# A change to a kernel

A Trainium2 kernel in raw Bass. Each change is traced through the code before it is run; then its result is given, and at the end why.

## The inputs

From the reference program:

~~~python
kernel_name = 'mk_adaln_d4_jaxref_r8_fcd7f0'
~~~

The reference program's inputs, by name, type and shape:

~~~text
L0_attn_hidden_states: float32 [2, 1024, 128]
L0_attn_W_in: float32 [512, 128]
L0_attn_conv_w: float32 [256, 1, 4]
L0_attn_conv_b: float32 [256]
L0_attn_W_x: float32 [40, 256]
L0_attn_W_dt: float32 [256, 8]
L0_attn_b_dt: float32 [256]
L0_attn_W_out: float32 [128, 256]
L0_attn_A_log: float32 [256, 16]
L0_attn_D: float32 [256]
L0_ffn_w_gate: float32 [352, 128]
L0_ffn_w_up: float32 [352, 128]
L0_ffn_w_down: float32 [128, 352]
L0_c: float32 [2, 128]
L0_wmod: float32 [128, 768]
L1_attn_W_q: float32 [128, 128]
L1_attn_b_q: float32 [128]
L1_attn_W_k: float32 [128, 128]
L1_attn_b_k: float32 [128]
L1_attn_W_v: float32 [128, 128]
L1_attn_b_v: float32 [128]
L1_attn_W_o: float32 [128, 128]
L1_attn_b_o: float32 [128]
L1_ffn_weight: float32 [128, 128]
L1_ffn_aux_weight1: float32 [128, 128]
L1_ffn_aux_weight2: float32 [128, 128]
L1_ffn_bias: float32 [128]
L1_c: float32 [2, 128]
L1_wmod: float32 [128, 768]
L2_attn_w_qkv: float32 [128, 384]
L2_attn_w_out: float32 [128, 128]
L2_ffn_gate_w: float32 [8, 128]
L2_ffn_wi_gate: float32 [8, 512, 128]
L2_ffn_wi_up: float32 [8, 512, 128]
L2_ffn_wo: float32 [8, 128, 512]
L2_c: float32 [2, 128]
L2_wmod: float32 [128, 768]
L3_attn_Wq: float32 [128, 128]
L3_attn_Wk: float32 [128, 128]
L3_attn_Wv: float32 [128, 128]
L3_attn_Wo: float32 [128, 128]
L3_attn_lambda_q1: float32 [8]
L3_attn_lambda_k1: float32 [8]
L3_attn_lambda_q2: float32 [8]
L3_attn_lambda_k2: float32 [8]
L3_attn_ln_w: float32 [16]
L3_attn_ln_b: float32 [16]
L3_ffn_gate_w: float32 [128, 8]
L3_ffn_w1: float32 [8, 128, 512]
L3_ffn_w2: float32 [8, 512, 128]
L3_c: float32 [2, 128]
L3_wmod: float32 [128, 768]
~~~

## The kernel

This version passes the check below. Parts that the changes do not touch are left out, as marked.

~~~python
from contextlib import ExitStack
import numpy as np
import concourse.bass as bass
from concourse import mybir
ALU = mybir.AluOpType
ACT = mybir.ActivationFunctionType
F32 = mybir.dt.float32
BF16 = mybir.dt.bfloat16
U32 = mybir.dt.uint32
I32 = mybir.dt.int32
AX_X = mybir.AxisListType.X
P = 128
D = 128
B, S = 2, 1024
NTOK = B * S
NT = NTOK // P
TPB = S // P
CH = 512
NCH = NTOK // CH
TPC = CH // P
NL = 4
LN_EPS = 1e-5
DI, DS, DTR, KC = 256, 16, 8, 4
ET = DI // P
FI, FB = 352, 16
FKT = [128, 128, 96]
XB, HB = D // FB, FI // FB
FP4_MAGIC = 1.5 * 2.0 ** 22
FP4_DOWN = 1.0 - 2.0 ** -22
NH, DH = 16, 8
L1_EPS = 1e-6
L2_SCALE = DH ** -0.5
NEG = -1.0e30
H3, D3, E3 = 8, 8, 16
LAMBDA_INIT = 0.8 - 0.6 * float(np.exp(-0.3 * 12))
L3_SCORE = float(D3) ** -0.25
L3_EPS = 1e-8
NE, FE = 8, 512
FT = FE // P
CAPACITY = 320
NBLK = (2 * NTOK + NE * (P - 1)) // P
NBUF, QBUF = 3, 6
LEAD = 1.3
NOWHERE = 1 << 20
ROUND = 1.5 * 2.0 ** 23
class Engine:
    def __init__(self, e, sem):
        self.e, self.sem, self.n, self.seen = e, sem, 0, {}
    def wait(self, *after):
        for mark in after:
            if mark is None:
                continue
            if isinstance(mark, list):
                self.wait(*mark)
                continue
            sem, value, key = mark
            if self.seen.get(key, 0) < value:
                self.e.wait_ge(sem, value)
                self.seen[key] = value
    def mark(self, ins):
        self.n += 1
        ins.then_inc(self.sem, 1)
        return (self.sem, self.n, id(self.sem))
def build_program(nc, A, out):
    with ExitStack() as top:
        _program(nc, A, out, top)
def _program(nc, A, out, top):
    def sem(name):
        return top.enter_context(nc.semaphore(name))
    def sb(name, shape, dt=F32, ctx=top):
        return ctx.enter_context(nc.sbuf_tensor("sb_" + name, shape, dt))
    PE = Engine(nc.tensor, sem("pe_done"))
    DV = Engine(nc.vector, sem("dve_done"))
    AC = Engine(nc.scalar, sem("act_done"))
    GP = Engine(nc.gpsimd, sem("pool_done"))
    SP = Engine(nc.sync, sem("sp_unused"))
    pe, dv, ac, gp, sp = nc.tensor, nc.vector, nc.scalar, nc.gpsimd, nc.sync
    def load(group_sem, pairs, eng=sp):
        for dst, src in pairs:
            eng.dma_start(dst, src).then_inc(group_sem, 16)
        return (group_sem, 16 * len(pairs), id(group_sem))
    def everyone():
        return [(E.sem, E.n, id(E.sem)) for E in (PE, DV, AC, GP)]
    ps = top.enter_context(nc.psum_tensor("ps", [P, 8, CH], F32))
    x = sb("x", [P, NT, D])
    hT = sb("hT", [P, NTOK])
    xn = sb("xn", [P, NT, D])
    ident = sb("ident", [P, P])
    modF = sb("modF", [P, NL, 4, B])
    gate = sb("gate", [P, NL, 2, B, D])
# ... lines 91 to 103 left out
    m_ident = load(sem("ld_ident"), [(ident[:], A["ident"])])
    marks = {}
# ... lines 106 to 108 left out
    for grp in ("mod", "l0", "f0", "l1", "l2", "f2", "l3"):
        names = [n for n in w if n.split("_")[1] == grp]
        marks[grp] = load(sem("ld_" + grp), [(w[n][:], A[n]) for n in names])
    fill = sem("fill")
    sp.dma_start(A["moe_y"].rearrange("(b p) r -> p b r", p=P),
                 A["c_f2_zero"].unsqueeze(1).to_broadcast([P, 2 * NT, D])).then_inc(fill, 16)
    m_fill = (fill, 16, id(fill))
    with mod_ctx as ctx:
        silb = sb("silb", [P, NL, B, P], ctx=ctx)
        gsign = sb("gsign", [P, NL, 2, B, D], ctx=ctx)
        AC.wait(marks["mod"])
        m = AC.mark(ac.activation(silc[:], w["c_mod_c"][:], ACT.Silu))
        DV.wait(m)
        m = DV.mark(dv.tensor_copy(silb[:], silc[:].unsqueeze(3).to_broadcast([P, NL, B, P])))
        PE.wait(m, marks["mod"])
        for l in range(NL):
            for j, part in enumerate((0, 1, 3, 4)):
# ... lines 126 to 129 left out
        rows = [(l, g, b, part) for l in range(NL) for g, part in ((0, 2), (1, 5)) for b in range(B)]
# ... lines 131 to 149 left out
        m_mod0 = DV.mark(dv.tensor_scalar(mod0[:, 1], mod0[:, 1], 1.0, None, ALU.add))
# ... lines 151 to 157 left out
        m_gate = DV.mark(dv.scalar_tensor_tensor(g_flat, s_flat, -1.0, g_flat, ALU.add, ALU.mult))
    m_half = GP.mark(gp.memset(half[:], -0.5))
    def fence():
        for E in (PE, DV, AC, GP, SP):
            E.wait(everyone())
    def normalise(m_x):
        DV.wait(m_x)
        for t in range(NT):
            m = DV.mark(dv.bn_stats(stats[:, t, :], x[:, t, :]))
        DV.wait(m, everyone())
        for t in range(NT):
            m = DV.mark(dv.bn_aggr(meanvar[:, t, :], stats[:, t, :]))
        GP.wait(m, m_half)
        m = GP.mark(gp.tensor_scalar(rstd[:], meanvar[:, :, 1], LN_EPS, None, ALU.add))
        GP.wait(m)
        m = GP.mark(gp.tensor_tensor(rstd[:], rstd[:], half[:], ALU.pow))
        DV.wait(m)
        out = []
        for t in range(NT):
            out.append(DV.mark(dv.tensor_scalar(xn[:, t, :], x[:, t, :], meanvar[:, t, 0:1], rstd[:, t:t + 1],
                                                ALU.subtract, ALU.mult)))
        return out
    def modulated(l, part, m_x):
        m_n = normalise(m_x)
        out = []
        for c in range(NCH):
            PE.wait(m_n[c * TPC + TPC - 1], m_ident)
            if c < 2:
                PE.wait(everyone())
            for t in range(TPC):
                i = pe.transpose(ps[:, c, t * P:(t + 1) * P], xn[:, c * TPC + t, :], ident[:])
            m = PE.mark(i)
            AC.wait(m, m_mod)
            b = c * CH // S
            out.append(AC.mark(ac.activation(hT[:, c * CH:(c + 1) * CH], ps[:, c, :], ACT.Identity,
                                             scale=modF[:, l, part * 2 + 1, b:b + 1],
                                             bias=modF[:, l, part * 2, b:b + 1])))
        return out
    def layer0_mixer(m_x, ctx):
        m_h = modulated(0, 0, m_x)
        wi, wx, wdt, wo = w["w_l0_in"], w["w_l0_x"], w["w_l0_dt"], w["w_l0_out"]
        vec, alog = w["w_l0_vec"], w["w_l0_alog"]
        xp = sb("xp", [P, ET, B, KC - 1 + S], ctx=ctx)
        gz = sb("gz", [P, ET, NTOK], ctx=ctx)
        u = sb("u", [P, ET, NTOK], ctx=ctx)
# ... lines 203 to 210 left out
        sel = sb("sel", [3 * 2 * DS, 2 * DS, P], BF16, ctx=ctx)
        DV.wait(marks["l0"], m_gate)
        m = DV.mark(dv.memset(xp[:, :, :, 0:KC - 1], 0.0))
        m_sel = DV.mark(dv.tensor_copy(sel[:], w["c_l0_sel"][:].unsqueeze(2).to_broadcast([96, 2 * DS, P])))
        for b in range(B):
            m_wog = DV.mark(dv.tensor_tensor(wog[:, b], wo[:], gate[:, 0, 0, b, :].unsqueeze(1).to_broadcast([P, ET, D]),
                                             ALU.mult))
        AC.wait(marks["l0"])
        m = AC.mark(ac.activation(negA[:], alog[:], ACT.Exp))
        DV.wait(m, m_ident)
        m_negA = DV.mark(dv.tensor_scalar(negA[:], negA[:], -1.0, None, ALU.mult))
        for et in range(ET):
            m_skip = DV.mark(dv.tensor_scalar(skip[:, et, :], ident[:], vec[:, et, 6:7], None, ALU.mult))
        free = [None] * 8
        m_xz = {}
        k = 0
        PE.wait(marks["l0"])
        for e in range(2 * ET):
            for c in range(NCH):
# ... lines 230 to 260 left out
        for c in range(NCH):
# ... lines 262 to 266 left out
                          start=e == 0, stop=e == ET - 1)
            for e in range(ET):
                t = pe.matmul(ps[32:64, 2 + bank, :], wx[:, e, DTR:DTR + 2 * DS], u[:, e, c * CH:(c + 1) * CH],
                              start=e == 0, stop=e == ET - 1)
            m = PE.mark(t)
            DV.wait(m)
            m_dtr = DV.mark(dv.tensor_scalar(dtr[:, c * CH:(c + 1) * CH], ps[0:DTR, bank, :], 0.0, 1.0,
                                             ALU.max, ALU.min))
            free[bank] = DV.mark(dv.tensor_copy(bcr[:, c * CH:(c + 1) * CH], ps[32:64, 2 + bank, :]))
            PE.wait(m_dtr)
            for e in range(ET):
                bank2 = 4 + 2 * (c % 2) + e
                PE.wait(free[bank2])
# ... lines 280 to 301 left out
        DV.wait(m)
        m_dtu = DV.mark(dv.tensor_tensor(dtu[:], dt[:], u[:], ALU.mult))
        SL = 4
        dA = sb("dA", [P, SL, CH], ctx=ctx)
        hs = sb("hs", [P, SL, CH], ctx=ctx)
        gs = sb("gs", [P, SL, CH], ctx=ctx)
        cs = sb("cs", [P, 2, S], ctx=ctx)
        NHF = S // CH
        NB_ = 3
        steps = [(b, n, e, hf) for b in range(B) for n in range(DS) for e in range(ET) for hf in range(NHF)]
        per_b = len(steps) // B
        m_b, m_dA, m_in, m_scan, m_gs, m_acc, m_cs = {}, {}, {}, {}, {}, {}, {}
        m_c = [free[3]]
        m_y0 = {}
        m_out = []
        def c_rows(k, hf):
            b, n = divmod(k, DS)
            PE.wait(m_sel, m_p, m_c[0])
            m = PE.mark(pe.matmul(ps[:, 3, :], sel[:, DS + n, :], bc3[:, b * S + hf * CH:b * S + (hf + 1) * CH],
                                  start=True, stop=True))
            AC.wait(m, m_gs.get((k - 1) * ET * NHF - 1))
            m_c[0] = m_cs[k, hf] = AC.mark(ac.activation(cs[:, k % 2, hf * CH:(hf + 1) * CH], ps[:, 3, :], ACT.Copy))
        def b_row(q):
            b, n, e, hf = steps[q]
            PE.wait(m_sel, m_p, m_scan.get(q - NB_), free[q % NB_])
            m_b[q] = PE.mark(pe.matmul(ps[:, q % NB_, :], sel[:, n, :], bc3[:, b * S + hf * CH:b * S + (hf + 1) * CH],
                                       start=True, stop=True))
        def decay(q):
            b, n, e, hf = steps[q]
            t0 = b * S + hf * CH
            AC.wait(m_dtu, m_negA, m_scan.get(q - SL))
            m_dA[q] = AC.mark(ac.activation(dA[:, q % SL, :], dt[:, e, t0:t0 + CH], ACT.Exp, scale=negA[:, e, n:n + 1]))
        def inputs_(q):
            b, n, e, hf = steps[q]
            t0 = b * S + hf * CH
            DV.wait(m_b[q], m_dtu)
            m_in[q] = DV.mark(dv.tensor_tensor(ps[:, q % NB_, :], dtu[:, e, t0:t0 + CH], ps[:, q % NB_, :], ALU.mult))
        def scan(q):
            b, n, e, hf = steps[q]
            DV.wait(m_in[q], m_dA[q], m_gs.get(q - SL), m_scan.get(q - 1) if hf else None)
            init = hs[:, (q - 1) % SL, CH - 1:CH] if hf else 0.0
            m_scan[q] = DV.mark(dv.tensor_tensor_scan(hs[:, q % SL, :], dA[:, q % SL, :], ps[:, q % NB_, :], init,
                                                      ALU.mult, ALU.add))
        def times_c(q):
            b, n, e, hf = steps[q]
            k = b * DS + n
            GP.wait(m_scan[q], m_cs[k, hf], m_acc.get(q - SL))
            m_gs[q] = GP.mark(gp.tensor_tensor(gs[:, q % SL, :], hs[:, q % SL, :], cs[:, k % 2, hf * CH:(hf + 1) * CH],
                                               ALU.mult))
        def accumulate(q):
            b, n, e, hf = steps[q]
            PE.wait(m_gs[q])
            m_acc[q] = PE.mark(pe.matmul(ps[:, 4 + e * NHF + hf, :], ident[:], gs[:, q % SL, :], start=False,
                                         stop=n == DS - 1))
        def y_start(b):
            PE.wait(m_skip, m_u[0, b], m_u[1, b], m_y0.get(b - 1), free[4], free[5], free[6], free[7])
            for e in range(ET):
                for hf in range(NHF):
                    t0 = b * S + hf * CH
                    pe.matmul(ps[:, 4 + e * NHF + hf, :], skip[:, e, :], u[:, e, t0:t0 + CH], start=True, stop=False)
        def y_take(b):
            for e in range(ET):
                DV.wait(m_acc[(b + 1) * per_b - 1])
                m_y0[b] = DV.mark(dv.tensor_scalar(
                    u[:, e, b * S:(b + 1) * S], ps[:, 4 + e * NHF:4 + (e + 1) * NHF, :].rearrange("p a n -> p (a n)"),
                    0.0, 1.0, ALU.max, ALU.min))
        def y_out(b):
            for e in range(ET):
                dst = u[:, e, b * S:(b + 1) * S]
                DV.wait(m_y0[b], m_gz)
                m = DV.mark(dv.tensor_tensor(dst, dst, gz[:, e, b * S:(b + 1) * S], ALU.mult))
                DV.wait(m)
                m_y = DV.mark(dv.tensor_scalar(dst, dst, 0.0, 1.0, ALU.max, ALU.min))
            for hf in range(NHF):
                PE.wait(m_y, m_wog, m_c[0])
                for t in range(TPC):
                    t0 = b * S + hf * CH + t * P
                    for e in range(ET):
                        i = pe.matmul(ps[:, 3, t * P:(t + 1) * P], u[:, e, t0:t0 + P], wog[:, b, e, :],
                                      start=e == 0, stop=e == ET - 1)
                m = PE.mark(i)
                xs = x[:, b * TPB + hf * TPC:b * TPB + (hf + 1) * TPC, :]
                DV.wait(m)
                m_c[0] = DV.mark(dv.tensor_tensor(xs, xs, ps[:, 3, :].rearrange("p (t d) -> p t d", t=TPC), ALU.add))
                m_out.append(m_c[0])
        NQ, LAG = len(steps), 3
# ... lines 388 to 409 left out
                    b = (q - LAG) // per_b
                    y_take(b)
                    if b + 1 < B:
                        y_start(b + 1)
                    y_out(b)
        return m_out
    def fp4(src, dst, rows, nb, tmp, small, m):
        n = nb * FB
        sc, rs = small[0:rows, 0, 0:nb], small[0:rows, 1, 0:nb]
        v, e = tmp[0:rows, 0, 0:n], tmp[0:rows, 1, 0:n]
        blk = lambda a: a.rearrange("p (k i) -> p k i", i=FB)
        wide = lambda a: a.unsqueeze(2).to_broadcast([rows, nb, FB])
        DV.wait(m)
        m = DV.mark(dv.tensor_reduce(sc, blk(src), AX_X, ALU.max, apply_absolute_value=True))
        DV.wait(m)
        m = DV.mark(dv.tensor_scalar(sc, sc, 1.0 / 6.0, 1e-12, ALU.mult, ALU.max))
        DV.wait(m)
        m = DV.mark(dv.reciprocal(rs, sc))
        DV.wait(m)
        m = DV.mark(dv.tensor_scalar(rs, rs, FP4_DOWN, None, ALU.mult))
        DV.wait(m)
        m = DV.mark(dv.tensor_tensor(blk(v), blk(src), wide(rs), ALU.mult))
        DV.wait(m)
        m = DV.mark(dv.tensor_scalar(e.bitcast(U32), v.bitcast(U32), 0x7F800000, None, ALU.bitwise_and))
        DV.wait(m)
        m = DV.mark(dv.tensor_scalar(e, e, 1.0, FP4_MAGIC, ALU.max, ALU.mult))
        DV.wait(m)
        m = DV.mark(dv.tensor_tensor(v, v, e, ALU.add))
        DV.wait(m)
        m = DV.mark(dv.tensor_tensor(v, v, e, ALU.subtract))
        DV.wait(m)
        return DV.mark(dv.tensor_tensor(blk(dst), blk(v), wide(sc), ALU.mult))
    def layer0_ffn(m_x, ctx):
        wgu, wdn = w["w_f0_gu"], w["w_f0_dn"]
        G = 4
        tmp = sb("f0_tmp", [P, 2, G * FI], ctx=ctx)
        small = sb("f0_small", [P, 2, G * HB], ctx=ctx)
        wq = sb("f0_wq", [P, 6, D], ctx=ctx)
        wguT = sb("f0_wguT", [P, 2, FI], ctx=ctx)
        wdq = sb("f0_wdq", [P, FI], ctx=ctx)
        wdT = sb("f0_wdT", [P, B, 3, D], ctx=ctx)
        hm = sb("f0_hm", [P, NT, D], ctx=ctx)
        xqT = sb("f0_xqT", [P, 2, P], ctx=ctx)
        sg = sb("f0_sg", [P, 2, FI], ctx=ctx)
        hh = sb("f0_hh", [P, 2, G, FI], ctx=ctx)
        hqT = sb("f0_hqT", [P, 2, 3, P], ctx=ctx)
        m_w = marks["f0"]
        for k in range(6):
            r = FKT[k % 3]
            m_w = fp4(wgu[0:r, k, :], wq[0:r, k, :], r, XB, tmp, small, m_w)
        PE.wait(everyone(), m_w, m_ident)
        for k in range(6):
            r = FKT[k % 3]
            i = pe.transpose(ps[:, k // 3, (k % 3) * P:(k % 3) * P + r], wq[0:r, k, :], ident[0:r, 0:r])
        m = PE.mark(i)
        DV.wait(m)
        m_gu = DV.mark(dv.tensor_copy(wguT[:], ps[:, 0:2, 0:FI]))
        m_w = fp4(wdn[:], wdq[:], P, HB, tmp, small, m_w)
        PE.wait(m_w)
        for k in range(3):
            i = pe.transpose(ps[0:FKT[k], 2, k * P:(k + 1) * P], wdq[:, k * P:k * P + FKT[k]], ident[:])
        m = PE.mark(i)
        DV.wait(m, m_gate)
        for b in range(B):
            for k in range(3):
                r = FKT[k]
                m_dn = DV.mark(dv.tensor_tensor(wdT[0:r, b, k, :], ps[0:r, 2, k * P:(k + 1) * P], gate[0:r, 0, 1, b, :],
                                                ALU.mult))
        m_n = normalise(m_x)
        m_q = []
        for g in range(NT // G):
            b = g * G // TPB
            hg = hm[:, g * G:(g + 1) * G, :]
            DV.wait(m_n[g * G + G - 1], m_mod0)
            bc = lambda k: mod0[:, k, b, :].unsqueeze(1).to_broadcast([P, G, D])
            m = DV.mark(dv.tensor_tensor(hg, xn[:, g * G:(g + 1) * G, :], bc(1), ALU.mult))
            DV.wait(m)
            m = DV.mark(dv.tensor_tensor(hg, hg, bc(0), ALU.add))
            flat = hg.rearrange("p t d -> p (t d)")
            m_q.append(fp4(flat, flat, P, G * XB, tmp, small, m))
        m_out = []
        free = {}
        m_xq, m_gu2, m_hh = {}, {}, {}
        for g in range(NT // G):
            for j in range(G):
                t = g * G + j
                PE.wait(m_q[g], m_xq.get(t - 1))
                m = PE.mark(pe.transpose(ps[:, 0, 0:P], hm[:, t, :], ident[:]))
                AC.wait(m, m_gu2.get(t - 2))
                m_xq[t] = AC.mark(ac.activation(xqT[:, t % 2, :], ps[:, 0, 0:P], ACT.Copy))
                PE.wait(m_xq[t], m_gu, m_hh.get(t - 1))
                pe.matmul(ps[:, 1, 0:FI], xqT[:, t % 2, :], wguT[:, 0, :], start=True, stop=True)
                m_gu2[t] = PE.mark(pe.matmul(ps[:, 2, 0:FI], xqT[:, t % 2, :], wguT[:, 1, :], start=True, stop=True))
                AC.wait(m_gu2[t], m_hh.get(t - 2))
                m = AC.mark(ac.activation(sg[:, t % 2, :], ps[:, 1, 0:FI], ACT.Silu))
                DV.wait(m, free.get(("hh", g - 2)))
                m_hh[t] = DV.mark(dv.tensor_tensor(hh[:, g % 2, j, :], sg[:, t % 2, :], ps[:, 2, 0:FI], ALU.mult))
            hf = hh[:, g % 2].rearrange("p t n -> p (t n)")
            m_hq = fp4(hf, hf, P, G * HB, tmp, small, m_hh[g * G + G - 1])
            PE.wait(free.get("down"))
            for j in range(G):
                t = g * G + j
                PE.wait(m_hq, free.get(("tp", t - 1)))
                for k in range(3):
                    i = pe.transpose(ps[0:FKT[k], 3, k * P:(k + 1) * P], hh[:, g % 2, j, k * P:k * P + FKT[k]], ident[:])
                m = PE.mark(i)
                free["hh", g] = m
                AC.wait(m, free.get(("dn", t - 2)))
                AC.mark(ac.activation(hqT[:, t % 2, 0:2, :], ps[:, 3, 0:2 * P].rearrange("p (k n) -> p k n", k=2), ACT.Copy))
                m = AC.mark(ac.activation(hqT[0:FKT[2], t % 2, 2, :], ps[0:FKT[2], 3, 2 * P:3 * P], ACT.Copy))
                free["tp", t] = m
                PE.wait(m, m_dn)
                for k in range(3):
                    i = pe.matmul(ps[:, 4, j * P:(j + 1) * P], hqT[0:FKT[k], t % 2, k, :],
                                  wdT[0:FKT[k], t // TPB, k, :], start=k == 0, stop=k == 2)
                free["dn", t] = m = PE.mark(i)
            xs = x[:, g * G:(g + 1) * G, :]
            DV.wait(m)
            free["down"] = DV.mark(dv.tensor_tensor(xs, xs, ps[:, 4, :].rearrange("p (t d) -> p t d", t=G), ALU.add))
            m_out.append(free["down"])
        return m_out
    def layer1_mixer(m_x, ctx):
        m_h = modulated(1, 0, m_x)
        wq, wkv, wo = w["w_l1_q"], w["w_l1_kv"], w["w_l1_o"]
        brow, bq = w["w_l1_rows"], w["w_l1_bq"]
        decc, decr, blk = w["c_l1_decc"], w["c_l1_decr"], w["c_l1_blk"]
# ... lines 536 to 545 left out
        eps = sb("l1_eps", [P, 1], ctx=ctx)
        DV.wait(marks["l1"], m_gate)
        m_1 = [DV.mark(dv.memset(ones[:], 1.0)), DV.mark(dv.memset(v[:, :, D:D + 1], 1.0)),
               DV.mark(dv.memset(eps[:], L1_EPS))]
# ... lines 550 to 553 left out
        for c in range(NCH):
            PE.wait(m_h[c], marks["l1"], everyone() if c == 0 else None)
            m = PE.mark(pe.matmul(ps[:, 4 + c, :], wq[:], hT[:, c * CH:(c + 1) * CH], start=True, stop=True))
            AC.wait(m, marks["l1"])
            m = AC.mark(ac.activation(qf[:, c * CH:(c + 1) * CH], ps[:, 4 + c, :], ACT.Relu, bias=bq[:, 0:1]))
            GP.wait(m, marks["l1"])
            o = c * CH % S
            m_qf.append(GP.mark(gp.tensor_tensor(qf[:, c * CH:(c + 1) * CH], qf[:, c * CH:(c + 1) * CH],
                                                 decr[:, o:o + CH], ALU.mult)))
        free = {}
        m_kv = {}
        for t in range(NT):
            bank = t % 4
            PE.wait(free.get(bank), m_1)
            pe.matmul(ps[:, bank, 0:2 * D], hT[:, t * P:(t + 1) * P], wkv[:], start=True, stop=False)
            m = PE.mark(pe.matmul(ps[:, bank, 0:2 * D], ones[:], brow[0:1, 0:2 * D], start=False, stop=True))
# ... lines 570 to 601 left out
        m_out = []
        for c in range(NCH):
            b = c * CH // S
            PE.wait(m_o[c], m_w, m)
            for j in range(TPC):
                t = c * TPC + j
# ... lines 608 to 614 left out
    def layer1_ffn(m_x, ctx):
# ... lines 616 to 619 left out
        th = sb("l1_th", [P, NT, D], ctx=ctx)
        PE.wait(everyone())
        m = PE.mark(pe.matmul(ps[:, 4, 0:D], wf[:, 1, :], wf[:, 0, :], start=True, stop=True))
        DV.wait(m)
# ... lines 624 to 628 left out
        m_w = DV.mark(dv.tensor_copy(w123[:], ps[:, 4, 0:D]))
        m_h = modulated(1, 1, m_x)
        m_out = []
        for c in range(NCH):
            b = c * CH // S
            PE.wait(m_h[c], m_w, m_1)
            for j in range(TPC):
                t = c * TPC + j
# ... lines 637 to 647 left out
    def layer2_mixer(m_x, ctx):
# ... lines 649 to 652 left out
        R = 9 * DH
        HG = 4
# ... lines 655 to 661 left out
        VR = DH + 1
# ... lines 663 to 679 left out
        free = {}
# ... lines 681 to 697 left out
        def split(u, i):
            c, j = units[u]
            cs_ = slice(c * CH, (c + 1) * CH)
            AC.wait(m_raw[u])
            m_p[j, c] = m = AC.mark(ac.activation(parts[:, j, i, cs_], raw[j][:, cs_], ACT.Copy))
            if i < 2:
                E_, e_ = (GP, gp) if j == 0 else (DV, dv)
                E_.wait(m)
                m_raw[u] = E_.mark(e_.tensor_tensor(raw[j][:, cs_], raw[j][:, cs_], parts[:, j, i, cs_], ALU.subtract))
# ... lines 707 to 722 left out
        NSET = B * NH // HG
# ... lines 724 to 726 left out
        def spill_parts(b):
            SP.wait([m_p[j, c] for j in range(2) for c in range(b * 2, b * 2 + 2)])
            for j in range(2):
                for d in range(3):
                    sp.dma_start(spill[j, :, d, :, b * S:(b + 1) * S], parts[:, j, d, b * S:(b + 1) * S]).then_inc(sp_sem[b], 16)
            m_spill[b] = (sp_sem[b], 96, id(sp_sem[b]))
# ... lines 733 to 813 left out
                def products(e, kt, width):
                    PE.wait(m_ex[e], bank_free[ob])
                    for g in range(HG):
                        v0 = ((b * TPB + kt) * NH + h0 + g) * VR
                        tt = pe.matmul(ps[32 * g:32 * g + 32, ob, CH - width:CH], v[:, v0:v0 + 32],
                                       pT[:, e % 2, g, 0:width], start=kt == 0, stop=kt == n_kt - 1,
                                       skip_group_check=True)
                    m_pv[e] = PE.mark(tt)
# ... lines 822 to 851 left out
                def back(m_copy=m_copy, ob=ob, t0=b * TPB + qc * TPC, h0=h0):
                    PE.wait(m_copy)
                    for t in range(TPC):
                        tt = pe.transpose(ps[:, ob, t * P:(t + 1) * P], oT[:, 0, t * P:(t + 1) * P], ident[:])
                    m_oT[0] = m = PE.mark(tt)
                    DV.wait(m)
                    src = ps[:, ob, :].rearrange("p (t g r) -> p t g r", t=TPC, g=HG)[:, :, :, 0:DH + 1]
                    bank_free[ob] = DV.mark(dv.tensor_copy(o[:, t0:t0 + TPC, h0:h0 + HG, :], src))
                to_tokens.append(back)
            m_s2[s] = m_pv[e]
        MAX_COST = HG * (sum((t + 1) * P for t in range(TPB)) + 100 * (TPB + TPB // 2))
        OUT_COST = sum(4 * ((qc + 1) * CH - max(qc * CH, kt * P)) for qc in range(S // CH) for kt in range((qc + 1) * TPC))
# ... lines 864 to 899 left out
        return project(m, m_w, wog, x_of=None)
    def project(m_on, m_w, wog, x_of=None):
# ... lines 902 to 919 left out
    def layer3_mixer(m_x, ctx):
        m_h = modulated(3, 0, m_x)
        wqkv, wo, vec, lamv, rope = w["w_l3_qkv"], w["w_l3_o"], w["w_l3_vec"], w["w_l3_lam"], w["c_l3_rope"]
        NQ = 2 * H3
# ... lines 924 to 927 left out
        sc = sb("l3_sc", [P, NT, 2, H3, H3], ctx=ctx)
# ... lines 929 to 934 left out
        hf = sb("l3_hf", [P, NT * H3], ctx=ctx)
# ... lines 936 to 949 left out
        free = {}
# ... lines 951 to 982 left out
        wide = stf.unsqueeze(2).to_broadcast([P, NT * 2 * H3, H3])
# ... lines 984 to 1044 left out
        wide = lambda a_: a_.unsqueeze(2).to_broadcast([P, NT, NE])
# ... lines 1046 to 1073 left out
        m_w = DV.mark(dv.tensor_tensor(top8[:, :, 0:2], top8[:, :, 0:2], s1[:].unsqueeze(2).to_broadcast([P, NT, 2]),
                                       ALU.mult))
# ... lines 1076 to 1084 left out
        blk = sb(tag + "_blk", [P, 4, NE], ctx=ctx)
# ... lines 1086 to 1098 left out
        flat = ohb[:].rearrange("p k t e -> p (k t e)")
# ... lines 1100 to 1153 left out
    def slot_tables(ctx, tag, slot, m_slot, top8, m_w, at_off):
        blk = sb(tag + "_sblk", [P, 2, NT], ctx=ctx)
# ... lines 1156 to 1160 left out
        tmp = sb(tag + "_tmp", [P, NBLK], ctx=ctx)
# ... lines 1162 to 1173 left out
        HT = NT // 2
# ... lines 1175 to 1209 left out
    def experts(m_x, ctx, l, tag, gw, w_in, w_up, w_out, func, capacity, m_weights):
        m_h = modulated(l, 1, m_x)
        h_rows, ysum = A["moe_h"], A["moe_y"]
        rows = sb(tag + "_rows", [P, 2, NT, D], ctx=ctx)
# ... lines 1214 to 1218 left out
        oh, top8, m_oh, m_w = softmax_top2(gw, ctx, tag, m_h)
# ... lines 1220 to 1231 left out
        tok, row, wt, m_tok, m_row, m_wt = slot_tables(ctx, tag, slot, m_slot, top8, m_w,
                                                              (rows[:, 1], xn))
        GP.wait(m_tok, m_row, m_fill, (put, 16 * NCH, id(put)))
        PE.wait(m_weights, m_owner, everyone())
        AC.wait(everyone())
        DV.wait(everyone())
        s_in = [sem(f"{tag}_in{j}") for j in range(QBUF)]
        s_out = [sem(f"{tag}_out{j}") for j in range(NBUF)]
        s_tr, s_x, s_up, s_act, s_gated, s_ht, s_hc, s_dn, s_y = (
            sem(f"{tag}_{n}") for n in ("tr", "x", "up", "act", "gated", "ht", "hc", "dn", "y"))
        def past(e, sem_, i, k, back=0):
            if not isinstance(i, int) or k - back >= 0:
                e.wait_ge(sem_, i * QBUF + (k - back + 1))
        def past_dma(e, sems, i, k, back=0):
            if not isinstance(i, int) or k - back >= 0:
                n = len(sems)
                e.wait_ge(sems[(k - back) % n], (i * (QBUF // n) + ((k - back) // n + 1)) * 16)
        def fetch(k):
            past(gp, s_tr, 0, k, QBUF)
            gp.indirect_dma_start(in_q[:, k % QBUF, :], None, h_rows,
                                  bass.IndirectOffsetOnAxis(ap=tok[:, k:k + 1], axis=0)).then_inc(s_in[k % QBUF], 16)
        def transpose_in(i, k):
            past_dma(pe, s_in, i, k)
            past(pe, s_x, i, k, 1)
            pe.transpose(ps[:, 6, 0:P], in_q[:, k % QBUF, 0:D], ident[:]).then_inc(s_tr, 1)
        def copy_in(i, k):
            past(ac, s_tr, i, k)
            past(ac, s_up, i, k, NBUF)
            ac.activation(xT[:, k % NBUF, :], ps[:, 6, 0:P], ACT.Copy).then_inc(s_x, 1)
        def up(i, k):
            e = pe.value_load(owner[0:1, bass.ds(i * QBUF + k, 1)], min_val=0, max_val=NE - 1)
            past(pe, s_x, i, k)
            past(pe, s_gated, i, k, 2)
            bank = 2 * (k % 2)
            m = pe.matmul(ps[:, bank, :], xT[:, k % NBUF, :], w_in[:, bass.ds(e, 1), :], start=True, stop=True)
            if w_up is not None:
                m = pe.matmul(ps[:, bank + 1, :], xT[:, k % NBUF, :], w_up[:, bass.ds(e, 1), :], start=True, stop=True)
            m.then_inc(s_up, 1)
        def act(i, k):
            past(ac, s_up, i, k)
            past(ac, s_ht, i, k, NBUF)
            ac.activation(hid[:, k % NBUF, :], ps[:, 2 * (k % 2), :], func).then_inc(s_act if w_up is not None else s_gated, 1)
        def gated(i, k):
            past(dv, s_act, i, k)
            dv.tensor_tensor(hid[:, k % NBUF, :], hid[:, k % NBUF, :], ps[:, 2 * (k % 2) + 1, :],
                             ALU.mult).then_inc(s_gated, 1)
        def transpose_hid(i, k):
            past(pe, s_gated, i, k)
            past(pe, s_hc, i, k, 1)
            for f in range(FT):
                m = pe.transpose(ps[:, 4, f * P:(f + 1) * P], hid[:, k % NBUF, f * P:(f + 1) * P], ident[:])
            m.then_inc(s_ht, 1)
        def copy_hid(i, k):
            e, eng = (ac, AC) if w_up is not None else (dv, DV)
            past(e, s_ht, i, k)
            past(e, s_dn, i, k, NBUF)
            if w_up is not None:
                m = ac.activation(hidT[:, k % NBUF, :], ps[:, 4, :], ACT.Copy)
            else:
                m = dv.tensor_copy(hidT[:, k % NBUF, :], ps[:, 4, :])
            m.then_inc(s_hc, 1)
        def down(i, k):
            e = pe.value_load(owner[0:1, bass.ds(i * QBUF + k, 1)], min_val=0, max_val=NE - 1)
            past(pe, s_hc, i, k)
            past(pe, s_y, i, k, 1)
            for f in range(FT):
                m = pe.matmul(ps[:, 7, 0:D], hidT[:, k % NBUF, f * P:(f + 1) * P],
                              w_out[:, bass.ds(e, 1), f, :], start=f == 0, stop=f == FT - 1)
            m.then_inc(s_dn, 1)
        def weigh(i, k):
            past(dv, s_dn, i, k)
            past_dma(dv, s_out, i, k, NBUF)
            dv.tensor_scalar(yb[:, k % NBUF, :], ps[:, 7, 0:D], wt[:, bass.ds(i * QBUF + k, 1)], None,
                             ALU.mult).then_inc(s_y, 1)
        def scatter(k):
            past(gp, s_y, 0, k)
            gp.indirect_dma_start(ysum, bass.IndirectOffsetOnAxis(ap=row[:, k:k + 1], axis=0),
                                  yb[:, k % NBUF, :], None, bounds_check=2 * NTOK - 1, oob_is_err=False
                                  ).then_inc(s_out[k % NBUF], 16)
        def blocks(e, parts):
            leads = [lead for _, lead in parts]
            first, last = QBUF, NBLK - max(leads)
            turns = (last - first) // QBUF
            def step(i, s):
                for part, lead in parts:
                    if not isinstance(i, int) or 0 <= s + lead < NBLK:
                        part(i, s + lead)
# ... lines 1319 to 1356 left out
    def layer2_ffn(m_x, ctx):
        return experts(m_x, ctx, 2, "f2", w["w_f2_gw"], w["w_f2_in"], w["w_f2_up"], w["w_f2_out"], ACT.Silu, CAPACITY,
                       [marks["f2i"], marks["f2o"]])
    def layer3_ffn(m_x, ctx):
        return experts(m_x, ctx, 3, "f3", w["w_l3_gw"], w["w_f3_in"], None, w["w_f3_out"], ACT.Gelu, None, marks["f3"])
    fence()
    m = m_x
    stages = [layer0_mixer, layer0_ffn, layer1_mixer, layer1_ffn, layer2_mixer, layer2_ffn, layer3_mixer, layer3_ffn]
    last_ctx = ExitStack()
    for i, stage in enumerate(stages[:STAGES]):
        for at, grp, names in ((1, "f2i", ("w_f2_in", "w_f2_up")), (5, "f2c", ("c_f2_iota", "c_f2_ids", "c_f2_block")), (5, "f2o", ("w_f2_out",)),
                               (5, "f3", ("w_f3_in", "w_f3_out"))):
            if i == at:
                for name in names:
                    w[name] = sb("s" + name, list(A[name].shape), ctx=last_ctx)
                marks[grp] = load(sem("ld_" + grp), [(w[n][:], A[n]) for n in names])
        with ExitStack() as ctx:
            m = stage(m, ctx)
        fence()
    st = sem("store")
    SP.wait(m, list(marks.values()))
    sp.dma_start(out.rearrange("(t p) d -> p t d", p=P), x[:]).then_inc(st, 16)
    sp.wait_ge(st, 16)
    last_ctx.close()
STAGES = 8
def laid_out(inp):
    f = np.float32
    bf = mybir.dt.np(BF16)
    T = lambda a: np.ascontiguousarray(np.asarray(a).T)
# ... lines 1386 to 1400 left out
    out["c_l0_sel"] = np.tile(np.eye(2 * DS), (3, 1)).astype(bf)
    out["c_l0_iota"] = np.tile(np.arange(NE, dtype=f), (P, 1))
# ... lines 1403 to 1416 left out
    out["c_l1_decr"] = np.tile(dec, (P, 1))
# ... lines 1418 to 1420 left out
    wq, wk, wv = np.split(inp["L2_attn_w_qkv"], 3, 1)
# ... lines 1422 to 1428 left out
    out["c_l2_rope"] = np.ascontiguousarray(np.stack([np.tile(np.concatenate([cos, cos]), (NH, 1)),
                                                      np.tile(np.concatenate([-sin, sin]), (NH, 1))], 1))
# ... lines 1431 to 1442 left out
    out["c_f2_iota"] = np.tile(np.arange(P, dtype=f), (P, 1))
    out["c_f2_zero"] = np.zeros((P, D), f)
    W = {n: inp["L3_attn_" + n] for n in ("Wq", "Wk", "Wv")}
# ... lines 1446 to 1448 left out
    out["w_l3_vec"] = np.tile(np.stack([inp["L3_attn_ln_w"], inp["L3_attn_ln_b"]])[None], (P, 1, 1))
    out["w_l3_lam"] = np.tile(np.stack([np.stack([inp["L3_attn_lambda_q1"], inp["L3_attn_lambda_q2"]]),
# ... lines 1451 to 1453 left out
    sign = np.tile(np.array([-1.0, 1.0], f), D3 // 2)
# ... lines 1455 to 1460 left out
def scratch(nc, A):
    for name, shape, dt in (("spill", (2, NH, 3, DH, NTOK), BF16), ("moe_h", (NTOK, D), F32),
                            ("moe_y", (2 * NTOK, D), F32)):
        A[name] = nc.dram_tensor(name, shape, dt, kind="Internal").ap()
def kernel(**inputs):
    import concourse.bacc as bacc
    from concourse.bass_utils import run_bass_kernel_spmd
    arrays = {n: np.ascontiguousarray(a) for n, a in laid_out({k: np.asarray(v) for k, v in inputs.items()}).items()}
    nc = bacc.Bacc("TRN2", target_bir_lowering=False, num_devices=1)
    A = {n: nc.dram_tensor(n, a.shape, mybir.dt.from_np(a.dtype), kind="ExternalInput").ap() for n, a in arrays.items()}
    scratch(nc, A)
    out = nc.dram_tensor("out", (NTOK, D), F32, kind="ExternalOutput").ap()
    build_program(nc, A, out)
    r = run_bass_kernel_spmd(nc, [arrays], core_ids=[0])
    return r.results[0]["out"].reshape(B, S, D)
~~~

## The check

Each version is built for the chip and then run in the instruction-level simulator with its race detector on. The run must end, and the outputs must be finite and agree with the reference within bounds. A version can fail by a data race, a semaphore race, a deadlock, NaN or inf, wrong values, a read of memory that it has not written, or a refusal by the build. The simulator fills memory that was never written with NaN and refuses most reads of bytes that still belong to an earlier tile.

## Change 1, to the kernel above

~~~diff
--- before.py
+++ after.py
@@ -193,6 +193,67 @@
                                              scale=modF[:, l, part * 2 + 1, b:b + 1],
                                              bias=modF[:, l, part * 2, b:b + 1])))
         return out
+    scratch_free = {}
+    def fp4_steps(src, dst, rows, nb, tmp, small, m):
+        n = nb * FB
+        sc, rs = small[0:rows, 0, 0:nb], small[0:rows, 1, 0:nb]
+        v, e = tmp[0:rows, 0, 0:n], tmp[0:rows, 1, 0:n]
+        blk = lambda a: a.rearrange("p (k i) -> p k i", i=FB)
+        wide = lambda a: a.unsqueeze(2).to_broadcast([rows, nb, FB])
+        steps = (
+            lambda: dv.tensor_reduce(sc, blk(src), AX_X, ALU.max, apply_absolute_value=True),
+            lambda: dv.tensor_scalar(sc, sc, 1.0 / 6.0, 1e-12, ALU.mult, ALU.max),
+            lambda: dv.reciprocal(rs, sc),
+            lambda: dv.tensor_scalar(rs, rs, FP4_DOWN, None, ALU.mult),
+            lambda: dv.tensor_tensor(blk(v), blk(src), wide(rs), ALU.mult),
+            lambda: dv.tensor_scalar(e.bitcast(U32), v.bitcast(U32), 0x7F800000, None, ALU.bitwise_and),
+            lambda: dv.tensor_scalar(e, e, 1.0, FP4_MAGIC, ALU.max, ALU.mult),
+            lambda: dv.tensor_tensor(v, v, e, ALU.add),
+            lambda: dv.tensor_tensor(v, v, e, ALU.subtract),
+            lambda: dv.tensor_tensor(blk(dst), blk(v), wide(sc), ALU.mult))
+        DV.wait(scratch_free.get(tmp.name))
+        for step in steps:
+            DV.wait(m)
+            m = scratch_free[tmp.name] = DV.mark(step())
+            yield m
+    def ffn0_weights(ctx):
+        wgu, wdn = w["w_f0_gu"], w["w_f0_dn"]
+        tmp = sb("f0w_tmp", [P, 2, FI], ctx=ctx)
+        small = sb("f0w_small", [P, 2, HB], ctx=ctx)
+        wq, wdq = wgu, wdn
+        got = {"guT": sb("f0_wguT", [P, 2, FI], ctx=ctx), "dT": sb("f0_wdT", [P, B, 3, D], ctx=ctx)}
+        def steps():
+            m_w = marks["f0"]
+            for k in range(6):
+                r = FKT[k % 3]
+                for m_w in fp4_steps(wgu[0:r, k, :], wq[0:r, k, :], r, XB, tmp, small, m_w):
+                    yield
+            got["m_q"] = m_w
+            for m_w in fp4_steps(wdn[:], wdq[:], P, HB, tmp, small, m_w):
+                yield
+            got["m_dq"] = m_w
+        got["steps"] = steps()
+        def transposed():
+            for _ in got["steps"]:
+                pass
+            PE.wait(everyone(), got["m_q"], got["m_dq"], m_ident)
+            for k in range(6):
+                r = FKT[k % 3]
+                i = pe.transpose(ps[:, 5 + k // 3, (k % 3) * P:(k % 3) * P + r], wq[0:r, k, :], ident[0:r, 0:r])
+            m = PE.mark(i)
+            DV.wait(m)
+            got["m_gu"] = DV.mark(dv.tensor_copy(got["guT"][:], ps[:, 5:7, 0:FI]))
+            for k in range(3):
+                i = pe.transpose(ps[0:FKT[k], 7, k * P:(k + 1) * P], wdq[:, k * P:k * P + FKT[k]], ident[:])
+            m = PE.mark(i)
+            DV.wait(m, m_gate)
+            for b in range(B):
+                for k in range(3):
+                    r = FKT[k]
+                    got["m_dn"] = DV.mark(dv.tensor_tensor(got["dT"][0:r, b, k, :], ps[0:r, 7, k * P:(k + 1) * P],
+                                                           gate[0:r, 0, 1, b, :], ALU.mult))
+        got["transposed"] = transposed
+        return got
     def layer0_mixer(m_x, ctx):
         m_h = modulated(0, 0, m_x)
         wi, wx, wdt, wo = w["w_l0_in"], w["w_l0_x"], w["w_l0_dt"], w["w_l0_out"]
@@ -270,6 +331,8 @@
                               start=e == 0, stop=e == ET - 1)
             m = PE.mark(t)
             DV.wait(m)
+            for _ in range(18):
+                next(f0w["steps"], None)
             m_dtr = DV.mark(dv.tensor_scalar(dtr[:, c * CH:(c + 1) * CH], ps[0:DTR, bank, :], 0.0, 1.0,
                                              ALU.max, ALU.min))
             free[bank] = DV.mark(dv.tensor_copy(bcr[:, c * CH:(c + 1) * CH], ps[32:64, 2 + bank, :]))
@@ -305,7 +368,7 @@
         dA = sb("dA", [P, SL, CH], ctx=ctx)
         hs = sb("hs", [P, SL, CH], ctx=ctx)
         gs = sb("gs", [P, SL, CH], ctx=ctx)
-        cs = sb("cs", [P, 2, S], ctx=ctx)
+        cs = xp[:].rearrange("p e b n -> p (e b n)")[:, 0:2 * S].rearrange("p (z n) -> p z n", z=2)
         NHF = S // CH
         NB_ = 3
         steps = [(b, n, e, hf) for b in range(B) for n in range(DS) for e in range(ET) for hf in range(NHF)]
@@ -413,120 +476,108 @@
                         y_start(b + 1)
                     y_out(b)
         return m_out
-    def fp4(src, dst, rows, nb, tmp, small, m):
-        n = nb * FB
-        sc, rs = small[0:rows, 0, 0:nb], small[0:rows, 1, 0:nb]
-        v, e = tmp[0:rows, 0, 0:n], tmp[0:rows, 1, 0:n]
-        blk = lambda a: a.rearrange("p (k i) -> p k i", i=FB)
-        wide = lambda a: a.unsqueeze(2).to_broadcast([rows, nb, FB])
-        DV.wait(m)
-        m = DV.mark(dv.tensor_reduce(sc, blk(src), AX_X, ALU.max, apply_absolute_value=True))
-        DV.wait(m)
-        m = DV.mark(dv.tensor_scalar(sc, sc, 1.0 / 6.0, 1e-12, ALU.mult, ALU.max))
-        DV.wait(m)
-        m = DV.mark(dv.reciprocal(rs, sc))
-        DV.wait(m)
-        m = DV.mark(dv.tensor_scalar(rs, rs, FP4_DOWN, None, ALU.mult))
-        DV.wait(m)
-        m = DV.mark(dv.tensor_tensor(blk(v), blk(src), wide(rs), ALU.mult))
-        DV.wait(m)
-        m = DV.mark(dv.tensor_scalar(e.bitcast(U32), v.bitcast(U32), 0x7F800000, None, ALU.bitwise_and))
-        DV.wait(m)
-        m = DV.mark(dv.tensor_scalar(e, e, 1.0, FP4_MAGIC, ALU.max, ALU.mult))
-        DV.wait(m)
-        m = DV.mark(dv.tensor_tensor(v, v, e, ALU.add))
-        DV.wait(m)
-        m = DV.mark(dv.tensor_tensor(v, v, e, ALU.subtract))
-        DV.wait(m)
-        return DV.mark(dv.tensor_tensor(blk(dst), blk(v), wide(sc), ALU.mult))
     def layer0_ffn(m_x, ctx):
-        wgu, wdn = w["w_f0_gu"], w["w_f0_dn"]
         G = 4
         tmp = sb("f0_tmp", [P, 2, G * FI], ctx=ctx)
         small = sb("f0_small", [P, 2, G * HB], ctx=ctx)
-        wq = sb("f0_wq", [P, 6, D], ctx=ctx)
-        wguT = sb("f0_wguT", [P, 2, FI], ctx=ctx)
-        wdq = sb("f0_wdq", [P, FI], ctx=ctx)
-        wdT = sb("f0_wdT", [P, B, 3, D], ctx=ctx)
+        wguT, wdT = f0w["guT"], f0w["dT"]
         hm = sb("f0_hm", [P, NT, D], ctx=ctx)
         xqT = sb("f0_xqT", [P, 2, P], ctx=ctx)
         sg = sb("f0_sg", [P, 2, FI], ctx=ctx)
         hh = sb("f0_hh", [P, 2, G, FI], ctx=ctx)
         hqT = sb("f0_hqT", [P, 2, 3, P], ctx=ctx)
-        m_w = marks["f0"]
-        for k in range(6):
-            r = FKT[k % 3]
-            m_w = fp4(wgu[0:r, k, :], wq[0:r, k, :], r, XB, tmp, small, m_w)
-        PE.wait(everyone(), m_w, m_ident)
-        for k in range(6):
-            r = FKT[k % 3]
-            i = pe.transpose(ps[:, k // 3, (k % 3) * P:(k % 3) * P + r], wq[0:r, k, :], ident[0:r, 0:r])
-        m = PE.mark(i)
-        DV.wait(m)
-        m_gu = DV.mark(dv.tensor_copy(wguT[:], ps[:, 0:2, 0:FI]))
-        m_w = fp4(wdn[:], wdq[:], P, HB, tmp, small, m_w)
-        PE.wait(m_w)
-        for k in range(3):
-            i = pe.transpose(ps[0:FKT[k], 2, k * P:(k + 1) * P], wdq[:, k * P:k * P + FKT[k]], ident[:])
-        m = PE.mark(i)
-        DV.wait(m, m_gate)
-        for b in range(B):
-            for k in range(3):
-                r = FKT[k]
-                m_dn = DV.mark(dv.tensor_tensor(wdT[0:r, b, k, :], ps[0:r, 2, k * P:(k + 1) * P], gate[0:r, 0, 1, b, :],
-                                                ALU.mult))
+        NG = NT // G
         m_n = normalise(m_x)
-        m_q = []
-        for g in range(NT // G):
+        f0w["transposed"]()
+        m_gu, m_dn = f0w["m_gu"], f0w["m_dn"]
+        m_out = []
+        free = {}
+        m_hm, m_q, m_xq, m_gu2, m_hh = {}, {}, {}, {}, {}
+        def modulate(g):
             b = g * G // TPB
             hg = hm[:, g * G:(g + 1) * G, :]
-            DV.wait(m_n[g * G + G - 1], m_mod0)
             bc = lambda k: mod0[:, k, b, :].unsqueeze(1).to_broadcast([P, G, D])
-            m = DV.mark(dv.tensor_tensor(hg, xn[:, g * G:(g + 1) * G, :], bc(1), ALU.mult))
-            DV.wait(m)
-            m = DV.mark(dv.tensor_tensor(hg, hg, bc(0), ALU.add))
-            flat = hg.rearrange("p t d -> p (t d)")
-            m_q.append(fp4(flat, flat, P, G * XB, tmp, small, m))
-        m_out = []
-        free = {}
-        m_xq, m_gu2, m_hh = {}, {}, {}
-        for g in range(NT // G):
+            E_, e_ = (DV, dv) if g == 0 else (GP, gp)
+            E_.wait(m_n[g * G + G - 1], m_mod0)
+            m = E_.mark(e_.tensor_tensor(hg, xn[:, g * G:(g + 1) * G, :], bc(1), ALU.mult))
+            E_.wait(m)
+            m_hm[g] = E_.mark(e_.tensor_tensor(hg, hg, bc(0), ALU.add))
+        def quantise_h(g):
+            flat = hm[:, g * G:(g + 1) * G, :].rearrange("p t d -> p (t d)")
+            for m_q[g] in fp4_steps(flat, flat, P, G * XB, tmp, small, m_hm[g]):
+                yield
+        def gate_up(g):
             for j in range(G):
                 t = g * G + j
+                z = t % 2
                 PE.wait(m_q[g], m_xq.get(t - 1))
                 m = PE.mark(pe.transpose(ps[:, 0, 0:P], hm[:, t, :], ident[:]))
                 AC.wait(m, m_gu2.get(t - 2))
-                m_xq[t] = AC.mark(ac.activation(xqT[:, t % 2, :], ps[:, 0, 0:P], ACT.Copy))
-                PE.wait(m_xq[t], m_gu, m_hh.get(t - 1))
-                pe.matmul(ps[:, 1, 0:FI], xqT[:, t % 2, :], wguT[:, 0, :], start=True, stop=True)
-                m_gu2[t] = PE.mark(pe.matmul(ps[:, 2, 0:FI], xqT[:, t % 2, :], wguT[:, 1, :], start=True, stop=True))
+                m_xq[t] = AC.mark(ac.activation(xqT[:, z, :], ps[:, 0, 0:P], ACT.Copy))
+                PE.wait(m_xq[t], m_gu, m_hh.get(t - 2))
+                pe.matmul(ps[:, 1 + 2 * z, 0:FI], xqT[:, z, :], wguT[:, 0, :], start=True, stop=True)
+                m_gu2[t] = PE.mark(pe.matmul(ps[:, 2 + 2 * z, 0:FI], xqT[:, z, :], wguT[:, 1, :], start=True, stop=True))
                 AC.wait(m_gu2[t], m_hh.get(t - 2))
-                m = AC.mark(ac.activation(sg[:, t % 2, :], ps[:, 1, 0:FI], ACT.Silu))
-                DV.wait(m, free.get(("hh", g - 2)))
-                m_hh[t] = DV.mark(dv.tensor_tensor(hh[:, g % 2, j, :], sg[:, t % 2, :], ps[:, 2, 0:FI], ALU.mult))
-            hf = hh[:, g % 2].rearrange("p t n -> p (t n)")
-            m_hq = fp4(hf, hf, P, G * HB, tmp, small, m_hh[g * G + G - 1])
-            PE.wait(free.get("down"))
+                m = AC.mark(ac.activation(sg[:, z, :], ps[:, 1 + 2 * z, 0:FI], ACT.Silu))
+                DV.wait(m, free.get(("hh", t - 2 * G)))
+                m_hh[t] = DV.mark(dv.tensor_tensor(hh[:, g % 2, j, :], sg[:, z, :], ps[:, 2 + 2 * z, 0:FI], ALU.mult))
+                yield
+        def down(g, m_hq):
+            PE.wait(free.get(("down", g - 2)))
+            bank = 6 + g % 2
             for j in range(G):
                 t = g * G + j
                 PE.wait(m_hq, free.get(("tp", t - 1)))
                 for k in range(3):
-                    i = pe.transpose(ps[0:FKT[k], 3, k * P:(k + 1) * P], hh[:, g % 2, j, k * P:k * P + FKT[k]], ident[:])
+                    i = pe.transpose(ps[0:FKT[k], 5, k * P:(k + 1) * P], hh[:, g % 2, j, k * P:k * P + FKT[k]], ident[:])
                 m = PE.mark(i)
-                free["hh", g] = m
+                free["hh", t] = m
                 AC.wait(m, free.get(("dn", t - 2)))
-                AC.mark(ac.activation(hqT[:, t % 2, 0:2, :], ps[:, 3, 0:2 * P].rearrange("p (k n) -> p k n", k=2), ACT.Copy))
-                m = AC.mark(ac.activation(hqT[0:FKT[2], t % 2, 2, :], ps[0:FKT[2], 3, 2 * P:3 * P], ACT.Copy))
+                AC.mark(ac.activation(hqT[:, t % 2, 0:2, :], ps[:, 5, 0:2 * P].rearrange("p (k n) -> p k n", k=2), ACT.Copy))
+                m = AC.mark(ac.activation(hqT[0:FKT[2], t % 2, 2, :], ps[0:FKT[2], 5, 2 * P:3 * P], ACT.Copy))
                 free["tp", t] = m
                 PE.wait(m, m_dn)
                 for k in range(3):
-                    i = pe.matmul(ps[:, 4, j * P:(j + 1) * P], hqT[0:FKT[k], t % 2, k, :],
+                    i = pe.matmul(ps[:, bank, j * P:(j + 1) * P], hqT[0:FKT[k], t % 2, k, :],
                                   wdT[0:FKT[k], t // TPB, k, :], start=k == 0, stop=k == 2)
-                free["dn", t] = m = PE.mark(i)
+                free["dn", t] = i = PE.mark(i)
+                yield
             xs = x[:, g * G:(g + 1) * G, :]
-            DV.wait(m)
-            free["down"] = DV.mark(dv.tensor_tensor(xs, xs, ps[:, 4, :].rearrange("p (t d) -> p t d", t=G), ALU.add))
-            m_out.append(free["down"])
+            DV.wait(i)
+            free["down", g] = DV.mark(dv.tensor_tensor(xs, xs, ps[:, bank, :].rearrange("p (t d) -> p t d", t=G), ALU.add))
+            m_out.append(free["down", g])
+            yield
+        for g in range(NG):
+            modulate(g)
+        for _ in quantise_h(0):
+            pass
+        for _ in gate_up(0):
+            pass
+        for _ in quantise_h(1):
+            pass
+        for g in range(NG + 1):
+            others = [down(g - 1, m_hq)] if g > 0 else []
+            if g + 1 < NG:
+                others.append(gate_up(g + 1))
+            if g < NG:
+                hf = hh[:, g % 2].rearrange("p t n -> p (t n)")
+                done = [m_hh[g * G + G - 1]]
+                for n, m in enumerate(fp4_steps(hf, hf, P, G * HB, tmp, small, done[0])):
+                    m_new = m
+                    if n >= 3:
+                        for o_ in others:
+                            next(o_, None)
+                for o_ in others:
+                    for _ in o_:
+                        pass
+                m_hq = m_new
+                if g + 2 < NG:
+                    for _ in quantise_h(g + 2):
+                        pass
+            else:
+                for o_ in others:
+                    for _ in o_:
+                        pass
         return m_out
     def layer1_mixer(m_x, ctx):
         m_h = modulated(1, 0, m_x)
@@ -1363,8 +1414,10 @@
     m = m_x
     stages = [layer0_mixer, layer0_ffn, layer1_mixer, layer1_ffn, layer2_mixer, layer2_ffn, layer3_mixer, layer3_ffn]
     last_ctx = ExitStack()
+    f0_ctx = ExitStack()
+    f0w = ffn0_weights(f0_ctx)
     for i, stage in enumerate(stages[:STAGES]):
-        for at, grp, names in ((1, "f2i", ("w_f2_in", "w_f2_up")), (5, "f2c", ("c_f2_iota", "c_f2_ids", "c_f2_block")), (5, "f2o", ("w_f2_out",)),
+        for at, grp, names in ((2, "f2i", ("w_f2_in", "w_f2_up")), (5, "f2c", ("c_f2_iota", "c_f2_ids", "c_f2_block")), (5, "f2o", ("w_f2_out",)),
                                (5, "f3", ("w_f3_in", "w_f3_out"))):
             if i == at:
                 for name in names:
@@ -1373,6 +1426,8 @@
         with ExitStack() as ctx:
             m = stage(m, ctx)
         fence()
+        if i == min(1, STAGES - 1):
+            f0_ctx.close()
     st = sem("store")
     SP.wait(m, list(marks.values()))
     sp.dma_start(out.rearrange("(t p) d -> p t d", p=P), x[:]).then_inc(st, 16)
~~~

### Trace

1. The hunks, in order.
   - `scratch_free`, `fp4_steps` and `ffn0_weights` are new. FP4 becomes a ten-step generator. Layer 0's FFN weights are quantised in place (`wq, wdq = wgu, wdn`), with new buffers `f0w_tmp`, `f0w_small`, `f0_wguT` and `f0_wdT`, and PSUM banks 5 to 7.
   - In the mixer's chunk loop, 18 `next` calls are put in before `m_dtr`.
   - `cs` becomes a view of the first 2*S columns of `xp`.
   - `fp4` is removed and `layer0_ffn` is rebuilt from generators: banks 0, 1 to 4, 5, 6 and 7; GPSIMD modulation for g>0.
   - `f2i` is allocated at stage 2 instead of 1; `f0_ctx` opens before the stages and closes after stage 1.

2. Step count of the weight generator. Six `wgu` pieces and one `wdn` give 7*10 = 70 yields. The mixer draws 4*18 = 72, so the generator ends in chunk 3 and sets `got["m_q"]` and `got["m_dq"]`. `next(..., None)` absorbs the surplus, and `for _ in got["steps"]` in `transposed` is then empty. `f0w` is assigned before the stage loop, so the closure resolves.

3. Is the in-place quantisation safe? `src` is read in the first and fifth steps. `dst` is written in the tenth, after `DV.wait(m)` on the ninth, and every step waits for the one before. The first step waits on `marks["f0"]`, the load. Rows are `0:r` with r = 128, 128, 96 as before. Scratch widths: XB*FB = 128 and HB*FB = 352 fit `[P, 2, FI]`; 22 fits `small`. `DV.wait(scratch_free.get(tmp.name))` orders the reuse of `sc`, which the previous tenth step reads.

4. Do the inserted steps break `DV.wait(m)` before `m_dtr`? That wait stays ahead of them on the same queue, and all inserted operands are in SBUF. `m_dtr` and the `bcr` copy still come after the PE mark. The awaited load was issued at the start, so no cycle arises.

5. Is `xp` dead when `cs` is first written? `xp` has 2*2*1027 = 4108 columns per partition; `cs` takes 0 to 2047, all of e=0,b=0 and most of e=0,b=1. The first write is the AC copy in `c_rows(0, hf)`, which waits for a PE matmul that waited on `m_sel, m_p, m_c[0]`. The convolution lines and the definition of `m_p` are left out. However, the same `m_p` guards `bc3` for both b=0 and b=1, so it must cover all four chunks. The `bcr` copy of chunk 3 follows `DV.wait(m)` on matmuls that read `u[:, e, ...]` for both e. `u` is the convolution's product, so the reads of `xp` lie before that chain. No printed later line reads `xp`. The suspicion closes on that chain; its left-out links are the residual risk.

6. Are later `cs` accesses still ordered? The two z slots are 0 to 1023 and 1024 to 2047. AC waits `m_gs.get((k - 1) * ET * NHF - 1)`, the last product of k-2, and GP waits `m_cs[k, hf]`. Nothing here changed. `cs` is an AP and is indexed as one.

7. Space. Stage 0 gains 2816+176+2816+3072 = 8880 bytes and loses 8192, a growth of 688 bytes. The total cannot be formed from the printed lines. Stage 1 sheds two [.., 8, 512] fp32 weights of 16 KiB each and the old `wq`, `wdq`, `wguT`, `wdT`. Contexts nest: `f0_ctx` closes after i=1's fence, before `last_ctx` allocates at i=2. The loads into reused bytes are issued by SP, which `fence()` made wait for everyone. `marks["f2i"]` exists before stage 5.

8. `transposed()`. `PE.wait(everyone(), ...)` follows the stage fence. k = 0 to 2 go to bank 5, k = 3 to 5 to bank 6; DV copies `ps[:, 5:7, 0:FI]`, waiting for the PE mark. The `wdq` transposes go to bank 7 while DV reads banks 5 and 6, so no bank is shared. The Trainium skill's PSUM page makes a simultaneous PE write and DVE read on one bank and quadrant an error, so later reuse matters. Bank 5 and 6 reuse in `down` comes after PE waited `m_gu` in `gate_up(0)`; bank 7's first use as `down(1)`'s output comes after `PE.wait(m, m_dn)`.

9. Modulation. g=0 runs on DV, g = 1 to 3 on GP. Operands are `xn`, `hm` and `mod0`; `hm` is SBUF, `xn` is SBUF. `mod0`'s allocation is left out; it persists across stages while banks are reused, so it is not PSUM. Each pair waits on `m_n[g*G+3]`, `m_mod0`, and between its two operations on its own mark, which covers Pool's cores running apart. `quantise_h` waits `m_hm[g]`.

10. Schedule with NG = 4. Before the loop: quantise 0, gate_up 0, quantise 1. g=0: quantise `hh` slot 0 while gate_up(1) runs, then quantise 2. g=1: down(0) with gate_up(2), then quantise 3. g=2: down(1) with gate_up(3). g=3: down(2). g=4: down(3). `m_q[g]` is complete before each gate_up(g), and `m_hq` is passed by value when `down` is made.

11. `hh` slot reuse: does gate_up(2) overwrite rows that down(0) has not transposed? At g=1, n=3, `others` advances down(0) first. j=0 sets `free["hh", 0]`; then gate_up(2) with t=8 asks for `("hh", 0)`. t=9 asks for 1, set one turn later by the same order. The last, t=15, asks for 7, set in down(1). Each lookup finds its mark. n = 3 to 9 gives seven calls, against five yields of `down` and four of `gate_up`.

12. Scratch `f0_tmp`: while `fp4_steps(hf...)` is interleaved, `down` and `gate_up` touch neither `tmp` nor `small`. `quantise_h(g+2)` starts after the generator ends and its first wait is `scratch_free`. 4*352 = 1408 fits.

13. Gate and up banks: z=0 uses 1 and 2, z=1 uses 3 and 4. PE waits `m_hh.get(t - 2)`; that DV product waited for the Silu which read bank 1+2z, so both readers are done. `sg[z]` waits `m_hh[t-2]`, `xqT[z]` waits `m_gu2[t-2]`, bank 0 waits `m_xq[t-1]`.

14. Down banks: bank 5 waits `("tp", t-1)` across groups too; `hqT` waits `("dn", t-2)`. Outputs alternate: g=0 bank 6, g=1 bank 7, g=2 bank 6 after `("down", 0)`, g=3 bank 7 after `("down", 1)`. DV's add of group g reads one bank while PE fills the other. All of `x` is read by `normalise` before any add writes it, with DV waits between.

15. Deadlock: every wait names a mark already emitted, since lookups that miss give None and none that is needed misses. No cross-queue cycle can form.

16. Weighing. No printed line gives a fault. The riskiest access is AC's first write of `cs` into `xp`, closed by `PE.wait(m_sel, m_p, m_c[0])` through `bc3` to all of `u`; second is 688 bytes more in stage 0. The forecast is a pass.

Verdict before the run: it passes the check (chance of passing: 86 in 100).

### Result

The version passed the check.

## Why change 1 passed

A near version failed with a data race:

~~~text
RaceCondition: Single-core race (core 0)
WRITE(sb_f0_hh) without proper synchronization with prior op READ(sb_f0_hh) which is PE instruction #489, but this WRITE is only synchronized with PE instructions through #488.
Prior Instruction I-3292 :  PE Matmult out=[dt.float32@ps_set+2560:[[4096, 128], [1, 128]]] in=[dt.float32@sb_ident_set:[[128, 128], [1, 128]], dt.float32@sb_f0_hh_set:[[2816, 128], [1, 128]]] start_tensor_calc=True stop_tensor_calc=True is_transpose=True tile_size=(128, 128) tile_position=(0, 0) 
[cut]
~~~

From that version to this one:

~~~diff
--- before.py
+++ after.py
@@ -520,5 +520,5 @@
                 AC.wait(m_gu2[t], m_hh.get(t - 2))
                 m = AC.mark(ac.activation(sg[:, z, :], ps[:, 1 + 2 * z, 0:FI], ACT.Silu))
-                DV.wait(m, free.get(("hh", g - 2)))
+                DV.wait(m, free.get(("hh", t - 2 * G)))
                 m_hh[t] = DV.mark(dv.tensor_tensor(hh[:, g % 2, j, :], sg[:, z, :], ps[:, 2 + 2 * z, 0:FI], ALU.mult))
                 yield
@@ -532,5 +532,5 @@
                     i = pe.transpose(ps[0:FKT[k], 5, k * P:(k + 1) * P], hh[:, g % 2, j, k * P:k * P + FKT[k]], ident[:])
                 m = PE.mark(i)
-                free["hh", g] = m
+                free["hh", t] = m
                 AC.wait(m, free.get(("dn", t - 2)))
                 AC.mark(ac.activation(hqT[:, t % 2, 0:2, :], ps[:, 5, 0:2 * P].rearrange("p (k n) -> p k n", k=2), ACT.Copy))
@@ -557,7 +557,7 @@
             pass
         for g in range(NG + 1):
-            others = [gate_up(g + 1)] if g + 1 < NG else []
-            if g > 0:
-                others.append(down(g - 1, m_hq))
+            others = [down(g - 1, m_hq)] if g > 0 else []
+            if g + 1 < NG:
+                others.append(gate_up(g + 1))
             if g < NG:
                 hf = hh[:, g % 2].rearrange("p t n -> p (t n)")
~~~

The riskiest reuse is the `hh` slot, which holds groups g and g+2. At g=1, `down(0)` transposes the rows that `gate_up(2)` overwrites. The passing version lists `down(g - 1, m_hq)` first, so turn j stores `free["hh", t]` for t=j before `gate_up(2)` evaluates `free.get(("hh", t - 2 * G))` for t=8+j. DV therefore waits for that transpose. The rule comes from the code: `free.get` returns None for a mark not yet emitted, and `Engine.wait` skips None.

In the near version `gate_up` came first and asked for `("hh", 0)` before `down(0)` had stored it, so its `hh` write lacked that wait. The message fits: the read goes to `ps_set+2560`, which is 5*512, bank 5 column 0, from the start of `hh`: the k=0 transpose of slot 0, j=0. PE #488 is likely the up matmul of t=8, whose mark `m_gu2[t]` the Silu before the write awaited, and #489 the first transpose of `down(0)`. The writer is cut, so the t=8 product is likely. Reordering alone would seem to suffice, since the key by g would then hold the mark of the same turn (not run); the key by t names the exact row.

On a chip. No chip run of this version is shown, and a pass in the simulator leaves that open.

The trace in hindsight. Step 11 decided it: `down(0)` advances first, t=8 finds `("hh", 0)`, t=15 finds 7; seven calls cover five and four yields.

Step 7 is false where "Stage 1 sheds" lists "`wguT`, `wdT`": these 2816 and 3072 bytes stay allocated in `f0_ctx` through stage 1, beside `f0w_tmp` and `f0w_small`, 2992 bytes. Only `wq` (3072) and `wdq` (1408) go, besides the two 16 KiB weights. Its 688 is right.

Step 5 rested on left-out convolution lines and the unseen `m_p`; step 9 inferred where `mod0` lives. The pass settles, in the build and the simulator, the space, the `cs` view of `xp` and `mod0` on GPSIMD. Step 16 ranked `cs` as riskiest; the near run shows the `hh` reuse was at least as fragile.

To carry over. When generators interleave a producer and consumer of a rotating buffer and waits come from a dictionary lookup, step the emission order by hand and check that each needed mark is stored before its lookup, since a missing one silently drops the wait.
